# A change to a kernel

A Trainium2 kernel in raw Bass. Each change is traced through the code before it is run; then its result is given, and at the end why.

## The kernel

This version passes the check below. Parts that the changes do not touch are left out, as marked.

~~~python
import numpy as np
import concourse.bass as bass
from concourse import mybir
from contextlib import ExitStack
f32 = mybir.dt.float32
i32 = mybir.dt.int32
bf16 = mybir.dt.bfloat16
ALU = mybir.AluOpType
ACT = mybir.ActivationFunctionType
AX = mybir.AxisListType
P = 128
N = 3125
E = 103125
F = 128
NB = -(-N // P)
NP = NB * P
# ... lines 17 to 20 left out
NV = -(-((E + NB * (P - 1)) // P) // 16) * 16
ROWS = NV * P
PADHI = 30
ds = bass.ds
class Core:
    spent = []
    def __init__(self, nc, ctx):
        self.nc, self.ctx, self.sems = nc, ctx, []
        ctx.callback(self.retire)
    def retire(self):
        self.spent.extend(self.sems)
        if len(self.spent) > 110:
            self.nc.clear_and_free_semaphores(list(self.spent))
            self.nc.all_engine_barrier()
            self.spent.clear()
    def sb(self, name, shape, dt=f32):
        return self.ctx.enter_context(self.nc.sbuf_tensor(name, shape, dt))
    def sem(self, name):
        self.sems.append(self.nc.alloc_semaphore(name=name))
        return self.sems[-1]
    def psum(self, name, shape):
        return self.ctx.enter_context(self.nc.psum_tensor(name, shape, f32))
    def dram(self, name, shape, dt=f32):
        return self.nc.dram_tensor(name, shape, dt, kind="Internal").ap()
def constants(nc, top):
    k = {}
    k["ones"] = top.sb("ones", [P, P])
# ... lines 48 to 55 left out
    k["before"] = top.sb("before", [P, P])
    k["iota"] = top.sb("iota", [P, P])
    k["iota_bf"] = top.sb("iota_bf", [P, P], bf16)
    k["part"] = top.sb("part", [P, 1])
# ... lines 60 to 96 left out
def load_keys(nc, k, src_in, dst_in, src_col, key_col, lo_col, key_row, lo_row, ps):
    NT = -(-NC // P)
# ... lines 99 to 102 left out
        rows = c.sb("key_rows", [P, NT, P])
        rows_s = c.sb("src_rows", [P, NT, P])
# ... lines 105 to 163 left out
        self.nc, self.k, self.a, self.out, self.ps = nc, k, a, out, ps
# ... lines 165 to 172 left out
        self.bias = c.sb("term_bias", [P, 3, H])
        self.zeroed, self.weights = c.sem("zeroed"), c.sem("term_weights")
        self.arrived = [c.sem(f"attr_in{j}") for j in range(2)]
        self.rows_in = [c.sem(f"term_rows_in{j}") for j in range(2)]
        self.types_in = [c.sem(f"term_types_in{j}") for j in range(2)]
        self.hots, self.hidden = c.sem("type_hots"), c.sem("dist_hidden")
# ... lines 179 to 191 left out
    def load(self, sp, i, j, whole=True):
# ... lines 193 to 214 left out
        nc.vector.tensor_scalar(self.type_of[:, :], self.k["part"][:, :], float(-self.TYPE0), None, ALU.add).then_inc(self.zeroed, 1)
# ... lines 216 to 265 left out
def sort_edges(nc, k, key_col, lo_col, keys, rec, chunk_block, ps, scratch, tag, a, ends):
# ... lines 267 to 270 left out
    with ExitStack() as ctx:
# ... lines 272 to 278 left out
        with ExitStack() as ctx2:
# ... lines 280 to 283 left out
            hots = s.sem("hots" + tag)
# ... lines 285 to 300 left out
                        nc.vector.tensor_tensor(onehot_lo[:, j, :, :], k["iota"][:, None, :].to_broadcast([P, GC, P]),
                                                lo_col[:, ds(at, GC)].rearrange("p (c o) -> p c o", o=1).to_broadcast([P, GC, P]),
                                                ALU.is_equal)
                        nc.vector.tensor_tensor(onehot_hi[:, j, :, :], k["iota"][:, None, 0:NB].to_broadcast([P, GC, NB]),
                                                hi_col[:, ds(at, GC)].rearrange("p (c o) -> p c o", o=1).to_broadcast([P, GC, NB]),
                                                ALU.is_equal).then_inc(hots, 1)
# ... lines 307 to 320 left out
        with ExitStack() as ctx2:
# ... lines 322 to 325 left out
            first = s.sb("first" + tag, [P, NB])
# ... lines 327 to 346 left out
                nc.vector.tensor_tensor_scan(upto[:, :], k["ones"][:, 0:NB], chunks[:, :], 0.0, ALU.mult, ALU.add).then_inc(step, 1)
# ... lines 348 to 363 left out
                nc.tensor.matmul(ps[:, 1, 0:NB], k["ones"][:, :], hist[:, :], start=True, stop=True).then_inc(step, 1)
# ... lines 365 to 369 left out
                    last = nc.tensor.matmul(ps[0:1, 4 + j, 0:NV // 2], k["ones"][0:NB, 0:1],
                                            reached[:, j * (NV // 2):(j + 1) * (NV // 2)], start=True, stop=True)
                last.then_inc(step, 1)
        with ExitStack() as ctx2:
# ... lines 374 to 388 left out
            rows_in = [s.sem(f"rows_in{j}" + tag) for j in range(2)]
            hots = s.sem("one_hots" + tag)
# ... lines 391 to 428 left out
                    nc.vector.tensor_tensor(hot_lo[:, j, 0:n, :], k["iota"][:, None, :].to_broadcast([P, n, P]),
                                            lo_col[:, ds(at, n)].rearrange("p (c o) -> p c o", o=1).to_broadcast([P, n, P]), ALU.is_equal)
                    nc.vector.tensor_tensor(hot_hi[:, j, 0:n, :], k["iota"][:, None, 0:NB].to_broadcast([P, n, NB]),
                                            hi_col[:, ds(at, n)].rearrange("p (c o) -> p c o", o=1).to_broadcast([P, n, NB]), ALU.is_equal)
                    nc.vector.tensor_scalar(hot_lo_t[:, j, 0:n, :], lrow[:, j, 0:n, :], k["part"][:, 0:1], None, ALU.is_equal).then_inc(hots, 1)
                    for g in range(n):
                        last = nc.vector.scalar_tensor_tensor(junk[:, j, g, 0:P], krow[:, j, g, :], key_col[:, ds(at + g, 1)], k["before"][:, :],
                                                              ALU.is_equal, ALU.mult, accum_out=inside[:, j, g:g + 1])
# ... lines 437 to 441 left out
                        last = nc.vector.scalar_tensor_tensor(junk[:, j, g, P:P + NB], k["iota"][:, 0:NB], hi_col[:, ds(at + g, 1)], ps[:, 2 + (j * G + g) % 4, 0:NB],
                                                              ALU.is_equal, ALU.mult, accum_out=base[:, j, g:g + 1])
# ... lines 444 to 487 left out
                def step(i, j, n, ahead=0):
                    at = i * (2 * G) + j * G
                    pe.wait_ge(hots, i * 2 + (j + 1))
                    for g in range(n):
                        pe.wait_ge(copied, at + (g + 1))
                        nc.tensor.matmul(ps[:, 0, 0:NB], hot_lo[:, j, g, :], hot_hi[:, j, g, :],
                                         start=False, stop=True, skip_group_check=True).then_inc(counted, 1)
                        if g < ahead:
                            terms.turn(pe, i + j, 1 - j, g, ahead)
                        pe.wait_ge(chain, at + (g + 1))
                        nc.tensor.matmul(ps[:, 2 + (j * G + g) % 4, 0:NB], hot_lo_t[:, j, g, :], run[:, j, g, :],
                                         start=True, stop=True).then_inc(looked, 1)
                    for g in range(n):
                        terms.multiply(pe, i, j, g, n)
# ... lines 502 to 511 left out
                def step(i, j, n, before):
                    at = i * (2 * G) + j * G
                    for g in range(n):
                        act.wait_ge(counted, at + (g + 2))
                        nc.scalar.activation(run[:, j, g, :], ps[:, 0, 0:NB], ACT.Copy).then_inc(copied, 1)
                    if before:
                        for g in range(n):
                            act.wait_ge(sent[j][g], i * 16)
                    nc.scalar.activation(out[:, j, 0:n, 0:2], keys[:, ds(at, n), :], ACT.Copy).then_inc(packed, 1)
# ... lines 521 to 534 left out
                def step(i, j, n):
                    pool.wait_ge(placed, i * 10 + (5 * j + 5))
                    pool.wait_ge(packed, i * 2 + (j + 1))
                    pool.wait_ge(terms.kept, i * 2 + (j + 2))
                    pool.sem_inc(admitted, 1)
                    for g in range(n):
                        nc.gpsimd.indirect_dma_start(rec, bass.IndirectOffsetOnAxis(pos[:, j, g:g + 1], 0),
                                                     out[:, j, g, :], None).then_inc(sent[j][g], 16)
# ... lines 543 to 551 left out
def sorted_index(nc, k, rec, g, ps):
    NT = -(-NV // P)
    W = rec.shape[1]
    with ExitStack() as ctx:
# ... lines 556 to 571 left out
        def _(dve):
            dve.wait_ge(loaded, 16)
            nc.vector.tensor_copy(g["loc"][:, :], r[:, 0:NV, 1]).then_inc(split, 1)
# ... lines 575 to 587 left out
                nc.tensor.transpose(ps[0:w, t, 0:P], g["loc"][:, t * P:t * P + w], k["ident"][:, :])
                nc.tensor.transpose(ps[0:w, t, P:2 * P], g["src_f"][:, t * P:t * P + w], k["ident"][:, :]).then_inc(turned, 1)
HIDC = 32
def load_weights(nc, top, a, k, sums):
# ... lines 592 to 596 left out
    def part(name, c0, c1, src):
# ... lines 598 to 604 left out
    w["src0"] = top.sb("w_src0", [P, 2 * F])
    w["dst0"] = top.sb("w_dst0", [P, 2 * F])
    w["bias0"] = top.sb("w_bias0", [P, 2 * F])
# ... lines 608 to 651 left out
    with ExitStack() as ctx:
# ... lines 653 to 662 left out
        def _(act):
            for table in sums:
                act.dma_start(table.rearrange("(p t) f -> p t f", p=P), k["zeros"][:, None, :].to_broadcast([P, NB + 1, F])).then_inc(cleared, 16)
            act.wait_ge(cleared, 16 * len(sums))
    return w
def wide(ps):
    return ps[:, :, :].rearrange("p b n -> p (b n)")
SPANS = [(a, min(a + 512, NP)) for a in range(0, NP, 512)]
def load_nodes(nc, k, x_in, xt, ps):
    LAST = N - (NB - 1) * P
# ... lines 673 to 694 left out
def layernorm(nc, k, xt, out, ps, tag, relu=True):
    with ExitStack() as ctx:
# ... lines 697 to 719 left out
        def _(act):
# ... lines 721 to 724 left out
            nc.scalar.activation(root[:, :], ps[0:NB, 7, 0:P], ACT.Sqrt, bias=k["eps"][0:NB, 0:1]).then_inc(rooted, 1)
        @block.vector
        def _(dve):
# ... lines 728 to 732 left out
            for s, (a, b) in enumerate(SPANS):
                dve.wait_ge(returned, s + 1)
                if relu:
# ... lines 736 to 738 left out
def node_rows(nc, k, parts, width, bias, dest, ps, tag, dram=None):
    with ExitStack() as ctx:
        c = Core(nc, ctx)
        made = c.sem("rows_made" + tag)
        kept = c.sem("rows_kept" + tag)
        stored = c.sem("rows_stored" + tag)
        block = ctx.enter_context(nc.Block())
        @block.tensor
        def _(pe):
            for t in range(NB):
                if t >= 8:
                    pe.wait_ge(kept, t - 7)
                for n, (xt, w) in enumerate(parts):
                    last = nc.tensor.matmul(ps[:, t % 8, 0:width], xt[:, t * P:(t + 1) * P], w,
                                            start=n == 0, stop=n == len(parts) - 1)
                last.then_inc(made, 1)
        @block.vector
        def _(dve):
            for t in range(NB):
                dve.wait_ge(made, t + 1)
                if bias is None:
                    nc.vector.tensor_copy(dest[:, t, 0:width], ps[:, t % 8, 0:width]).then_inc(kept, 1)
                else:
                    nc.vector.tensor_tensor(dest[:, t, 0:width], ps[:, t % 8, 0:width], bias, ALU.add).then_inc(kept, 1)
        @block.sync
        def _(sp):
            if dram is not None:
                sp.wait_ge(kept, NB)
                sp.dma_start(dram.rearrange("(t p) f -> p t f", p=P), dest[:, :, 0:width]).then_inc(stored, 16)
                sp.wait_ge(stored, 16)
U = 8
ITERS = NV // (2 * U)
WORK = 7
def load_blocks(nc, chunk_block, at, n, most):
    return nc.values_load_multi_w_load_instructions(chunk_block[0:1, ds(at, n)], engines=[mybir.EngineType.PE],
                                                    min_val=0, max_val=most, skip_runtime_bounds_check_because=
                                                    "sort_edges counts the node blocks begun: 1 to NB, less one")[1]
def zero_accumulators(nc, k, ps):
# ... lines 777 to 787 stand in the diff
        relu = c.sb("relu" + tag, [P, 2, U, F])
# ... lines 789 to 828 stand in the diff
                                                     bass.IndirectOffsetOnAxis(idx[:, j, q:q + 1], 0)).then_inc(gathered[j][q], 16)
        @block.vector
# ... lines 831 to 859 stand in the diff
                        dot_att(i, j, m - 1)
# ... lines 861 to 924 stand in the diff
        rows = c.sb("acc_rows" + tag, [P, NP])
        out, ready, turned = c.sem("acc_out" + tag), c.sem("acc_ready" + tag), c.sem("acc_turned" + tag)
        block = ctx.enter_context(nc.Block())
        @block.vector
        def _(dve):
            if n_sums:
                nc.vector.tensor_copy(sums[:, :], wide(ps)[:, NP:NP + n_sums]).then_inc(out, 1)
            else:
                dve.sem_inc(out, 1)
            nc.vector.tensor_copy(rows[:, :], wide(ps)[:, 0:NP]).then_inc(out, 1)
            if scale is not None:
                dve.wait_ge(out, 2)
                scale(dve, rows, out)
            dve.wait_ge(turned, 1)
            nc.vector.tensor_copy(acc_t[:, :], wide(ps)[:, 0:NP])
        @block.tensor
        def _(pe):
            pe.wait_ge(out, 7 if scale is not None else 2)
            for t in range(NB):
                last = nc.tensor.transpose(wide(ps)[:, t * P:(t + 1) * P], rows[:, t * P:(t + 1) * P], k["ident"][:, :])
            last.then_inc(turned, 1)
def global_vector(nc, k, w, ht, glob, ps):
    with ExitStack() as ctx:
# ... lines 948 to 952 left out
        def _(dve):
            nc.vector.tensor_reduce(mean[:, :], ht[:, 0:N], AX.X, ALU.add).then_inc(meaned, 1)
# ... lines 955 to 961 left out
        def _(act):
            act.wait_ge(ready, 1)
            nc.scalar.activation(glob[:, :], ps[:, 0, 0:1], ACT.Relu, bias=w["glb_b"][:, 0:1])
def update_nodes(nc, k, w, ht, acc_t, sums, glob, ps, tag):
    with ExitStack() as ctx:
        c = Core(nc, ctx)
        bias = c.sb("msg_bias" + tag, [P, NB, F])
# ... lines 969 to 974 left out
        def _(dve):
            nc.vector.tensor_tensor(bias[:, :, :], w["msg_b2"][:, None, :].to_broadcast([P, NB, F]),
# ... lines 977 to 980 left out
            nc.vector.tensor_scalar(ht[:, :], ht[:, :], w["upd_b2"][:, 0:1], glob[:, 0:1], ALU.add, ALU.add).then_inc(moved, 1)
            dve.wait_ge(moved, 1)
            dve.wait_ge(new_made, 1)
            nc.vector.tensor_tensor(ht[:, :], ht[:, :], wide(ps)[:, 0:NP], ALU.add)
        @block.tensor
        def _(pe):
            pe.wait_ge(biased, 1)
            for t in range(NB):
                at = slice(t * P, (t + 1) * P)
                nc.tensor.matmul(wide(ps)[:, at], w["msg_w2"][:, :], acc_t[:, at], start=True, stop=False)
                last = nc.tensor.matmul(wide(ps)[:, at], bias[:, t, :], k["ident"][:, :], start=False, stop=True)
            last.then_inc(agg_made, 1)
            pe.wait_ge(agg_kept, 1)
            for a, b in SPANS:
                nc.tensor.matmul(wide(ps)[:, a:b], w["upd_w1h"][:, :], ht[:, a:b], start=True, stop=False)
# ... lines 996 to 1002 left out
        def _(act):
            act.wait_ge(hid_made, 1)
            nc.scalar.activation(hid[:, :], wide(ps)[:, 0:NP], ACT.Relu, bias=w["upd_b1"][:, 0:1]).then_inc(hid_kept, 1)
def add_into(nc, xt, terms, tag):
    with ExitStack() as ctx:
        c = Core(nc, ctx)
        added = c.sem("x_added" + tag)
        block = ctx.enter_context(nc.Block())
        @block.vector
        def _(dve):
            for n, term in enumerate(terms):
                if n:
                    dve.wait_ge(added, n)
                nc.vector.tensor_tensor(xt[:, :], xt[:, :], term, ALU.add).then_inc(added, 1)
STEPS0 = 2
def layer0(nc, k, w, g, table, xt, ps):
    with ExitStack() as ctx:
        c = Core(nc, ctx)
        ht = c.sb("ht0", [P, NP])
        glob = c.sb("glob", [P, 1])
        layernorm(nc, k, xt, ht, ps, "0")
        global_vector(nc, k, w, ht, glob, ps)
        for step in range(STEPS0):
# ... lines 1026 to 1035 stand in the diff
                sums = r.sb("att_sums" + tag, [P, NB])
                collect(nc, k, ps, acc_t, sums, NB, tag)
                update_nodes(nc, k, w, ht, acc_t, sums, glob, ps, tag)
        add_into(nc, xt, [ht[:, :]], "0")
TABLES = 4
VISITS = 5
POOLED = 79
DENSE = NV - POOLED * U
HALVES = ((0, NP // 2), (NP // 2, NP))
SWEEP = NP // 2
f16 = mybir.dt.float16
def neighbour_adds(nc, k, g, rows, sums, dense, ps, tag):
    with ExitStack() as ctx:
        c = Core(nc, ctx)
        srow = c.sb("src_rows" + tag, [P, 2, U * P])
        hot = c.sb("hot" + tag, [P, 2, U, P], bf16)
        equal = c.sb("equal" + tag, [P, 2, U, P], bf16)
# ... lines 1053 to 1055 left out
        idx = c.sb("idx" + tag, [P, 2, U], i32)
# ... lines 1057 to 1067 left out
        rows_in = [c.sem(f"rin{j}" + tag) for j in range(2)]
        locs_in = [c.sem(f"lin{j}" + tag) for j in range(2)]
        lifted, matched, shifted, placed = c.sem("lifted" + tag), c.sem("matched" + tag), c.sem("shifted" + tag), c.sem("placed" + tag)
        counted, kept, summed, made = c.sem("counted" + tag), c.sem("cnt_kept" + tag), c.sem("summed" + tag), c.sem("rows_made" + tag)
        numbered, divided = c.sem("numbered" + tag), c.sem("divided" + tag)
        located, spread, fetched, lined, joined = c.sem("located" + tag), c.sem("spread" + tag), c.sem("fetched" + tag), c.sem("lined" + tag), c.sem("joined" + tag)
# ... lines 1074 to 1077 left out
        CH = 2 * U
        HALF = U // 2
        LAST = POOLED // 2
# ... lines 1081 to 1085 left out
        def _(sp):
            def load(i, j):
                sp.dma_start(srow[:, j, :], g["src_row"][ds((i * CH + j * U) * P, U * P)].rearrange("(o n) -> o n", o=1)
                             .to_broadcast([P, U * P])).then_inc(rows_in[j], 16)
            def load_locs(i, j, h):
                sp.dma_start(locs[:, j, :], g["loc_row"][ds(dense_chunk(i, j, h) * P, VISITS * P)].rearrange("(o n) -> o n", o=1)
# ... lines 1092 to 1101 left out
            with sp.Fori(1, TURN) as i:
                both(i, 0)
            with sp.Fori(TURN, LAST) as i:
# ... lines 1105 to 1111 left out
        def _(dve):
            nc.vector.tensor_scalar(lift[:, :], g["src_f"][:, :], k["spare"][:, 0:1], None, ALU.subtract).then_inc(lifted, 1)
            dve.wait_ge(lifted, 1)
            def match(i, j, again):
                at = i * CH + j * U
                dve.wait_ge(rows_in[j], i * 16 + 16)
                if again:
                    dve.wait_ge(counted, i * 4 + (2 * j - 2))
                nc.vector.tensor_tensor(hot[:, j, :, :], k["iota"][:, None, :].to_broadcast([P, U, P]),
                                        g["loc"][:, ds(at, U)].rearrange("p (c o) -> p c o", o=1).to_broadcast([P, U, P]), ALU.is_equal)
                for q in range(U):
                    last = nc.vector.scalar_tensor_tensor(equal[:, j, q, :], srow[:, j, q * P:(q + 1) * P], g["src_f"][:, ds(at + q, 1)],
                                                          k["upto"][:, :], ALU.is_equal, ALU.mult, accum_out=left[:, j, q:q + 1])
                last.then_inc(matched, 1)
                dve.wait_ge(matched, i * 2 + (j + 1))
                nc.vector.scalar_tensor_tensor(moved_by[:, j, :], left[:, j, :], 1.0, lift[:, ds(at, U)], ALU.is_equal, ALU.mult).then_inc(shifted, 1)
            def place(i, j, again):
# ... lines 1129 to 1132 left out
                nc.vector.tensor_scalar(idx[:, j, :], moved_by[:, j, :], k["spare"][:, 0:1], None, ALU.add).then_inc(placed, 1)
            def take(i, j, h):
                dve.wait_ge(summed, i * 4 + (2 * j + h + 1))
                nc.vector.tensor_copy(out[:, j, h * HALF:(h + 1) * HALF, :].rearrange("p q f -> p (q f)"), ps[:, 6, :]).then_inc(made, 1)
            def locate(i, j, again):
# ... lines 1138 to 1140 left out
                nc.vector.tensor_scalar(turned[:, j, :], locs[:, j, :], k["part"][:, 0:1], None, ALU.is_equal).then_inc(located, 1)
            def line(i, j, h, visits, again):
                for v in visits:
                    if again:
                        dve.wait_ge(joined, i * VI + ((j - 1) * VISITS + v + 1))
                    nc.vector.tensor_scalar(wide_hot[:, v, :], upward[:, :], src_of[h][:, ds(dense_chunk(i, j, h) + v, 1)], None, ALU.is_equal).then_inc(spread, 1)
            def divide():
                nc.vector.tensor_copy(parts[:, :, 0, :], rows[:, :, :]).then_inc(divided, 1)
                dve.wait_ge(divided, 1)
                nc.vector.tensor_tensor(rest[:, :, :], rows[:, :, :], parts[:, :, 0, :], ALU.subtract).then_inc(divided, 1)
# ... lines 1151 to 1158 left out
            def step(i, j, h, again):
                match(i, j, again)
                locate(i, j, again)
                line(i, j, h, (0, 1), True)
                place(i, j, again)
                take(i, j, 0)
                line(i, j, h, (2, 3), True)
                take(i, j, 1)
                line(i, j, h, (4,), True)
# ... lines 1168 to 1192 left out
        def _(act):
            def keep(i, j, h, again):
                act.wait_ge(counted, i * 4 + (2 * j + h + 1))
                if again:
                    act.wait_ge(summed, i * 4 + (2 * j + h - 3))
# ... lines 1198 to 1203 left out
            def step(i, j, again):
                keep(i, j, 0, again)
                keep(i, j, 1, again)
                for v in range(VISITS):
                    edge(i, j, v, not again and j * VISITS + v < 2)
# ... lines 1209 to 1226 left out
        def _(pe):
# ... lines 1228 to 1236 left out
            def total(i, j, h, blocks, again):
# ... lines 1238 to 1244 left out
                last.then_inc(summed, 1)
# ... lines 1246 to 1270 left out
            def step(i, j, h, again, opens):
                blocks = load_blocks(nc, g["block"], i * CH + j * U, U, NB - 1)
                there = dense_blocks(i, j, h)
                count(i, j, 0, again)
                count(i, j, 1, again)
                visit(i, j, 0, there, opens, False)
                total(i, j, 0, blocks, True)
                visit(i, j, 1, there, False, False)
                total(i, j, 1, blocks, True)
                for v in range(2, VISITS):
                    visit(i, j, v, there, False, False)
            blocks = load_blocks(nc, g["block"], 0, U, NB - 1)
# ... lines 1283 to 1287 left out
            there = dense_blocks(0, 0, 0)
# ... lines 1289 to 1301 left out
            there = dense_blocks(LAST, 1, 1)
# ... lines 1303 to 1308 left out
            def step(i, j, again):
                pool.wait_ge(placed, i * 2 + (j + 1))
                for q in range(U):
                    if q % HALF == 0:
                        pool.wait_ge(made, i * 4 + (2 * j + q // HALF + 1))
                    if q >= TABLES:
                        pool.wait_ge(sent[j][q - TABLES], i * 16 + 16)
                    elif j == 1:
                        pool.wait_ge(sent[0][q + U - TABLES], i * 16 + 16)
                    elif again:
                        pool.wait_ge(sent[1][q + U - TABLES], i * 16)
                    pool.sem_inc(admitted, 1)
                    nc.gpsimd.indirect_dma_start(sums[q % TABLES], bass.IndirectOffsetOnAxis(idx[:, j, q:q + 1], 0),
                                                 out[:, j, q, :], None, compute_op=ALU.add).then_inc(sent[j][q], 16)
# ... lines 1323 to 1331 left out
def gather_sums(nc, k, sums, ps):
    with ExitStack() as ctx:
        c = Core(nc, ctx)
        part = c.sb("sums_in", [P, TABLES, NB, F])
# ... lines 1336 to 1353 left out
def gin_nodes(nc, k, w, ht, dense, acc_t, out, ps):
    with ExitStack() as ctx:
# ... lines 1356 to 1360 left out
        mixed, made, kept, step = c.sem("gin_mixed"), c.sem("gin_made"), c.sem("gin_kept"), c.sem("gin_steps")
        squared, rooted, cut, last_made = c.sem("gin_squared"), c.sem("gin_rooted"), c.sem("gin_cut"), c.sem("gin_last")
# ... lines 1363 to 1404 left out
def layer1(nc, k, w, g, sums, xt, ps):
    with ExitStack() as ctx:
        c = Core(nc, ctx)
        ht = c.sb("ht1", [P, NP])
# ... lines 1409 to 1411 left out
        with ExitStack() as rctx:
            rows = Core(nc, rctx).sb("rows1", [P, NB, F])
# ... lines 1414 to 1419 left out
def edge_products(nc, k, g, table, wide_row, here, width, got, spool, ps, tag, terms=None):
    with ExitStack() as ctx:
        c = Core(nc, ctx)
        extra = width - F
        idx = c.sb("idx" + tag, [P, 2, U], i32)
        there = c.sb("there" + tag, [P, 2, U, wide_row])
        rows = c.sb("locrows" + tag, [P, 2, U * P], bf16)
        hot_t = c.sb("hot_t" + tag, [P, 2, U * P])
        prod = c.sb("prod" + tag, [P, 2, U, F])
        indexed, admitted, hots, spread = c.sem("indexed" + tag), c.sem("adm" + tag), c.sem("hots" + tag), c.sem("spread" + tag)
        multiplied, summed = c.sem("multiplied" + tag), c.sem("headed" + tag)
        gathered = [[c.sem(f"gat{j}{q}" + tag) for q in range(U)] for j in range(2)]
        rows_in = [c.sem(f"rin{j}" + tag) for j in range(2)]
# ... lines 1433 to 1435 left out
        CH = 2 * U
        PR = U // 2
# ... lines 1438 to 1477 left out
        def _(dve):
# ... lines 1479 to 1485 left out
                nc.vector.tensor_scalar(hot_t[:, j, :], rows[:, j, :], k["part"][:, 0:1], None, ALU.is_equal).then_inc(hots, 1)
            def combine(i, j):
                at = i * CH + j * U
                def heads(m):
                    dve.wait_ge(multiplied, i * (2 * PR) + (2 * PR + j * PR + m + 1))
                    nc.vector.tensor_reduce(got[:, ds(at + 2 * m, 2), 0, :], prod[:, j, 2 * m:2 * m + 2, :].rearrange("p q (h d) -> p q h d", h=H),
                                            AX.X, ALU.add).then_inc(summed, 1)
                for m in range(PR):
                    for q in (2 * m, 2 * m + 1):
                        dve.wait_ge(gathered[j][q], i * 16 + 16)
                    dve.wait_ge(spread, i * (2 * PR) + (2 * PR + j * PR + m + 1))
                    bank = ps[:, WORK, 0:2 * width].rearrange("p (q f) -> p q f", q=2)
                    if extra:
                        nc.vector.tensor_copy(got[:, ds(at + 2 * m, 2), 1, :], bank[:, :, F:width])
                    nc.vector.tensor_tensor(prod[:, j, 2 * m:2 * m + 2, :], there[:, j, 2 * m:2 * m + 2, 0:F], bank[:, :, 0:F],
                                            ALU.mult).then_inc(multiplied, 1)
                    if m:
                        heads(m - 1)
                heads(PR - 1)
                nc.vector.tensor_copy(idx[:, j, :], g["src"][:, ds(at + CH, U)]).then_inc(indexed, 1)
# ... lines 1506 to 1515 left out
        def _(pe):
            pe.sem_inc(spread, 2 * PR)
            def target_rows(i, j):
                blocks = load_blocks(nc, g["block"], i * CH + j * U, U, NB - 1)
# ... lines 1520 to 1531 left out
def hgt_pass(nc, k, g, table, query, rec, low, ps):
    tag = "2"
    GROUPS = RING * LOOPS
    with ExitStack() as ctx:
        c = Core(nc, ctx)
        here = c.sb("here" + tag, [P, NB, F])
        idx = c.sb("idx" + tag, [P, RING, U], i32)
        there = c.sb("there" + tag, [P, RING, U, 2 * F])
        rows = c.sb("locrows" + tag, [P, 2, U * P], bf16)
        hot_t = c.sb("hot_t" + tag, [P, 2, U * P])
        hot_s = c.sb("hot_s" + tag, [P, 2, U, P])
        prod = c.sb("prod" + tag, [P, 2, U, F])
# ... lines 1544 to 1555 left out
        row_made, row_kept = c.sem("query_made" + tag), c.sem("query_kept" + tag)
        admitted, landed, hots, spread = c.sem("adm" + tag), c.sem("landed" + tag), c.sem("hots" + tag), c.sem("spread" + tag)
        multiplied, summed = c.sem("multiplied" + tag), c.sem("headed" + tag)
        scaled, masked, topped, turned = c.sem("rel_scaled" + tag), c.sem("masked" + tag), c.sem("topped" + tag), c.sem("most_turned" + tag)
        reduced, shifted, faded, weighed = c.sem("most_reduced" + tag), c.sem("shifted" + tag), c.sem("faded" + tag), c.sem("weighed" + tag)
        rescaled, placed, added, lowered = c.sem("rescaled" + tag), c.sem("msg_placed" + tag), c.sem("added" + tag), c.sem("lowered" + tag)
        prepared, starts = c.sem("prepared" + tag), c.sem("starts_spread" + tag)
        gathered = [[c.sem(f"fetched{j}_{q}_" + tag) for q in range(U)] for j in range(RING)]
        indexed = [c.sem(f"indexed{j}" + tag) for j in range(RING)]
        rows_in = [c.sem(f"rin{j}" + tag) for j in range(2)]
        rel_in = [c.sem(f"rel_in{j}" + tag) for j in range(2)]
        block = ctx.enter_context(nc.Block())
        CH = RING * U
# ... lines 1569 to 1606 left out
            nc.vector.tensor_scalar(empty[:, :], g["loc"][:, :], 0.0, -FAR, ALU.is_lt, ALU.mult).then_inc(prepared, 1)
# ... lines 1608 to 1614 left out
            nc.vector.tensor_tensor(passed[:, :, :], k["iota"][:, None, 0:NB].to_broadcast([P, GROUPS, NB]),
                                    begun_all[:, :].rearrange("p (n o) -> p n o", o=1).to_broadcast([P, GROUPS, NB]), ALU.is_lt).then_inc(prepared, 1)
# ... lines 1617 to 1621 left out
                nc.vector.tensor_scalar(hot_t[:, j % 2, :], rows[:, j % 2, :], k["part"][:, 0:1], None, ALU.is_equal).then_inc(hots, 1)
# ... lines 1623 to 1646 left out
                nc.vector.tensor_tensor(hot_s[:, j % 2, :, :], k["iota"][:, None, :].to_broadcast([P, U, P]),
                                        g["loc"][:, ds(i * CH + j * U, U)].rearrange("p (c o) -> p c o", o=1).to_broadcast([P, U, P]), ALU.is_equal)
# ... lines 1649 to 1691 left out
            def weigh(i, j, n):
                b = j % 2
                now = nc.values_load_multi_w_load_instructions(g["block"][0:1, ds(i * CH + j * U, 1)], engines=[mybir.EngineType.Activation],
                                                               min_val=0, max_val=NB - 1, skip_runtime_bounds_check_because=
                                                               "sort_edges counts the node blocks begun: 1 to NB, less one")[1]
                act.wait_ge(shifted, i * RING + (j + 1))
                if n is None or n >= 2:
                    act.wait_ge(added, i * RING + (j - 1))
                nc.scalar.activation(ex[:, b, :, :], dots[:, b, :, :], ACT.Exp, bias=shift[:, b:b + 1]).then_inc(weighed, 1)
                nc.scalar.activation(fade[:, b:b + 1], shift[:, 1 - b:2 - b], ACT.Exp, bias=shift[:, b:b + 1], scale=-1.0).then_inc(faded, 1)
                act.wait_ge(faded, i * RING + (j + 1))
                if n is None or n >= 1:
                    act.wait_ge(added, i * RING + j)
                acc = wide(ps)[:, ds(now[0] * F, F)]
                tot = wide(ps)[:, ds(now[0] * H + NP, H)]
                nc.scalar.activation(acc, acc, ACT.Copy, scale=fade[:, b:b + 1])
                nc.scalar.activation(tot, tot, ACT.Copy, scale=fade[:, b:b + 1]).then_inc(rescaled, 1)
# ... lines 1709 to 1725 left out
            nc.tensor.matmul(ps[:, WORK, 0:GROUPS], k["ones"][0:1, :], begun[:, :], start=True, stop=True).then_inc(starts, 1)
# ... lines 1727 to 1809 left out
            nc.vector.tensor_scalar(hot[:, :], kind[:, :], k["part"][0:T, 0:1], None, ALU.is_equal).then_inc(hotted, 1)
# ... lines 1811 to 1839 left out
        step, done = c.sem("elu_steps"), c.sem("elu_exp")
# ... lines 1841 to 1857 left out
        ht = c.sb("ht2", [P, NP])
# ... lines 1859 to 1886 left out
RING = 4
LOOPS = NV // (RING * U)
# ... lines 1889 to 1892 left out
def node_id_rows(nc, k, g, gid, ps):
    NT = -(-NV // P)
# ... lines 1895 to 1989 left out
            def combine(i, j, more):
                b = j % 2
                for m in range(PR):
                    for q in (2 * m, 2 * m + 1):
                        dve.wait_ge(gathered[j][q], i * 16 + 16)
                    dve.wait_ge(spread, i * (RING * PR) + (2 * PR + j * PR + m + 1))
                    bank = ps[:, m, 0:2 * WIDTH].rearrange("p (q f) -> p q f", q=2)
                    nc.vector.tensor_copy(kept[:, b, 2 * m:2 * m + 2, :], bank[:, :, F:WIDTH])
                    nc.vector.tensor_tensor(prod[:, b, 2 * m:2 * m + 2, :], there[:, j, 2 * m:2 * m + 2, :], bank[:, :, 0:F],
                                            ALU.mult).then_inc(multiplied, 1)
                if more:
                    nc.vector.tensor_copy(idx[:, j, :], src[:, ds(i * CC + (CC + j // 2), 1), b * U:(b + 1) * U].rearrange("p o s -> p (o s)")).then_inc(indexed, 1)
                dve.wait_ge(multiplied, i * (RING * PR) + (RING * PR + j * PR + PR))
                nc.vector.tensor_reduce(dots[:, b, :, :], prod[:, b, :, :].rearrange("p q (h d) -> p q h d", h=H), AX.X, ALU.add).then_inc(reduced, 1)
                dve.wait_ge(terms_in[b], i * (CC * 16) + (j // 2 * 16 + 16))
                dve.wait_ge(reduced, i * RING + (j + 1))
                nc.vector.scalar_tensor_tensor(dots[:, b, :, :], dots[:, b, :, :], float(DH) ** -0.5, term[:, b, :, 0:H], ALU.mult, ALU.add).then_inc(added, 1)
                dve.wait_ge(added, i * RING + (j + 1))
                nc.vector.tensor_tensor(dots[:, b, :, :], dots[:, b, :, :], kept[:, b, :, :], ALU.mult).then_inc(scaled, 1)
                dve.wait_ge(scaled, i * RING + (j + 1))
                dve.wait_ge(flipped, i * CC + (j // 2 + 1))
                nc.vector.tensor_tensor(score[:, j // 2 % 2, b * U * H:(b + 1) * U * H].rearrange("p (s h) -> p s h", h=H), dots[:, b, :, :],
                                        term[:, b, :, H:2 * H], ALU.add).then_inc(scored, 1)
# ... lines 2013 to 2270 left out
def scale_add_store(nc, k, xt, y, gamma, beta, out, ps):
    LAST = N - (NB - 1) * P
# ... lines 2273 to 2409 left out
~~~

## The check

Each version is built for the chip and then run in the instruction-level simulator with its race detector on. The run must end, and the outputs must be finite and agree with the reference within bounds. A version can fail by a data race, a semaphore race, a deadlock, NaN or inf, wrong values, a read of memory that it has not written, or a refusal by the build. The simulator fills memory that was never written with NaN and refuses most reads of bytes that still belong to an earlier tile. The race detector takes semaphore waits and drains, with what follows from them, as order. Queue order serves between TensorE's matmuls and transposes, except in the row-tile case below; on another engine it does not order a compute instruction's write after an earlier compute instruction's read, whatever the distance. It also counts as data races, when nothing orders them, two engines on one PSUM bank and 32-partition quadrant, reads included; two matmuls from different row tiles of one tiling mode into one bank and quadrant; and two Pool instructions in which different Q7 cores both read or both write the same 16 partitions, the cores being counted from each operand's start partition. A wait on an engine's compute instruction covers its earlier compute instructions. Most reads of SBUF or PSUM bytes last written under another tensor's name are refused, padding included.

## Change 1, to the kernel above

~~~diff
--- before.py
+++ after.py
@@ -777,11 +777,12 @@
     for b in range(WORK):
         last = nc.tensor.matmul(ps[:, b, :], k["zeros"][:, :], k["zeros4"][:, :], start=True, stop=True, skip_group_check=True)
     return last
-def attention_messages(nc, k, w, g, table, here, ps, tag):
-    with ExitStack() as ctx:
-        c = Core(nc, ctx)
-        idx = c.sb("idx" + tag, [P, 2, U], i32)
-        there = c.sb("there" + tag, [P, 2, U, 2 * F])
+def attention_messages(nc, k, w, g, table, ht, ps, tag):
+    with ExitStack() as ctx:
+        c = Core(nc, ctx)
+        here = c.sb("here" + tag, [P, NB, 2 * F])
+        idx = c.sb("idx" + tag, [P, RING, U], i32)
+        there = c.sb("there" + tag, [P, RING, U, 2 * F])
         rows = c.sb("locrows" + tag, [P, 2, U * P], bf16)
         hot_t = c.sb("hot_t" + tag, [P, 2, U * P])
         hot_s = c.sb("hot_s" + tag, [P, 2, U, P])
@@ -789,40 +790,41 @@
         prod = c.sb("prod" + tag, [P, 2, U, F])
         dot = c.sb("dot" + tag, [P, 2, U])
         att = c.sb("att" + tag, [P, 2, U])
-        indexed = [c.sem(f"indexed{j}" + tag) for j in range(2)]
+        row_made, row_kept = c.sem("dst_made" + tag), c.sem("dst_kept" + tag)
+        indexed = [c.sem(f"indexed{j}" + tag) for j in range(RING)]
         admitted, passed = c.sem("adm" + tag), c.sem("passed" + tag)
-        gathered = [[c.sem(f"gat{j}{q}" + tag) for q in range(U)] for j in range(2)]
+        gathered = [[c.sem(f"gat{j}{q}" + tag) for q in range(U)] for j in range(RING)]
         rows_in = [c.sem(f"rin{j}" + tag) for j in range(2)]
         hots = c.sem("hots" + tag)
         spread = c.sem("spread" + tag)
         summed, cut, dotted = c.sem("summed" + tag), c.sem("cut" + tag), c.sem("dotted" + tag)
         gated, weighted, added = c.sem("gated" + tag), c.sem("weighted" + tag), c.sem("added" + tag)
         block = ctx.enter_context(nc.Block())
-        CH = 2 * U
+        CH = RING * U
         PR = U // 2
         @block.sync
         def _(sp):
-            for j in range(2):
+            for j in range(RING):
                 sp.dma_start(idx[:, j, :], g["src"][:, j * U:(j + 1) * U]).then_inc(indexed[j], 16)
-            with sp.Fori(0, ITERS) as i:
-                for j in range(2):
-                    sp.wait_ge(hots, i * 2 + (j + 1))
-                    sp.dma_start(rows[:, j, :], g["loc_row"][ds((i * CH + j * U) * P, U * P)].rearrange("(o n) -> o n", o=1)
-                                 .to_broadcast([P, U * P])).then_inc(rows_in[j], 16)
+            with sp.Fori(0, LOOPS) as i:
+                for j in range(RING):
+                    sp.wait_ge(hots, i * RING + (j + 1))
+                    sp.dma_start(rows[:, j % 2, :], g["loc_row"][ds((i * CH + j * U) * P, U * P)].rearrange("(o n) -> o n", o=1)
+                                 .to_broadcast([P, U * P])).then_inc(rows_in[j % 2], 16)
                     for q in range(U):
                         sp.wait_ge(gathered[j][q], i * 16 + 16)
                     sp.sem_inc(passed, 1)
                     sp.dma_start(idx[:, j, :], g["src"][:, ds(i * CH + (CH + j * U), U)]).then_inc(indexed[j], 16)
-            for j in range(2):
-                sp.wait_ge(indexed[j], 16 * (ITERS + 1))
+            for j in range(RING):
+                sp.wait_ge(indexed[j], 16 * (LOOPS + 1))
         @block.gpsimd
         def _(pool):
-            with pool.Fori(0, ITERS) as i:
-                for j in range(2):
+            with pool.Fori(0, LOOPS) as i:
+                for j in range(RING):
                     pool.wait_ge(indexed[j], i * 16 + 16)
                     for q in range(U):
                         if q % 2 == 0:
-                            pool.wait_ge(cut, i * CH // 2 + (j * PR + q // 2 + 1))
+                            pool.wait_ge(cut, i * RING * PR + (j * PR + q // 2 + 1))
                         pool.wait_ge(dotted, i * CH + (j * U + q + 1))
                         pool.sem_inc(admitted, 1)
                         nc.gpsimd.indirect_dma_start(there[:, j, q, :], None, table,
@@ -831,29 +833,34 @@
         def _(dve):
             dve.sem_inc(hots, 2)
             dve.sem_inc(dotted, CH)
+            for t in range(NB):
+                dve.wait_ge(row_made, t + 1)
+                nc.vector.tensor_tensor(here[:, t, :], ps[:, t % 7, 0:2 * F], w["bias0"][:, :], ALU.add).then_inc(row_kept, 1)
             def hot_nodes(i, j):
-                dve.wait_ge(rows_in[j], i * 16 + 16)
-                dve.wait_ge(spread, i * (2 * PR) + (j * PR + PR))
-                nc.vector.tensor_scalar(hot_t[:, j, :], rows[:, j, :], k["part"][:, 0:1], None, ALU.is_equal).then_inc(hots, 1)
+                dve.wait_ge(rows_in[j % 2], i * (RING // 2 * 16) + (j // 2 * 16 + 16))
+                dve.wait_ge(spread, i * (RING * PR) + (j * PR))
+                nc.vector.tensor_scalar(hot_t[:, j % 2, :], rows[:, j % 2, :], k["part"][:, 0:1], None, ALU.is_equal).then_inc(hots, 1)
             def dot_att(i, j, m):
-                dve.wait_ge(summed, i * (2 * PR) + (j * PR + m + 1))
+                dve.wait_ge(summed, i * (RING * PR) + (j * PR + m + 1))
+                if m == 0:
+                    dve.wait_ge(gated, i * RING + (j + 1))
                 for q in (2 * m, 2 * m + 1):
-                    nc.vector.scalar_tensor_tensor(prod[:, j, q, :], there[:, j, q, F:2 * F], 0.0, w["att_w2"][:, :],
-                                                   ALU.max, ALU.mult, accum_out=dot[:, j, q:q + 1]).then_inc(dotted, 1)
+                    nc.vector.scalar_tensor_tensor(prod[:, j % 2, q, :], there[:, j, q, F:2 * F], 0.0, w["att_w2"][:, :],
+                                                   ALU.max, ALU.mult, accum_out=dot[:, j % 2, q:q + 1]).then_inc(dotted, 1)
             def weigh(i, j, m):
                 if m == 0:
-                    dve.wait_ge(gated, i * 2 + (j + 1))
+                    dve.wait_ge(gated, i * RING + (j + 3))
                     dve.wait_ge(added, i * CH + (j * U + U))
                 for q in (2 * m, 2 * m + 1):
-                    nc.vector.tensor_scalar(hot_s[:, j, q, :], k["iota"][:, :], g["loc"][:, ds(i * CH + (j * U + q), 1)],
-                                            att[:, j, q:q + 1], ALU.is_equal, ALU.mult).then_inc(weighted, 1)
+                    nc.vector.tensor_scalar(hot_s[:, j % 2, q, :], k["iota"][:, :], g["loc"][:, ds(i * CH + (j * U + q), 1)],
+                                            att[:, j % 2, q:q + 1], ALU.is_equal, ALU.mult).then_inc(weighted, 1)
             def combine(i, j, before, after):
                 for m in range(PR):
                     if before is not None:
                         weigh(*before, m)
                     for q in (2 * m, 2 * m + 1):
                         dve.wait_ge(gathered[j][q], i * 16 + 16)
-                    dve.wait_ge(spread, i * (2 * PR) + (2 * PR + j * PR + m + 1))
+                    dve.wait_ge(spread, i * (RING * PR) + (2 * PR + j * PR + m + 1))
                     pair = there[:, j, 2 * m:2 * m + 2, :].rearrange("p q f -> p (q f)")
                     nc.vector.tensor_tensor(pair, pair, ps[:, WORK, :], ALU.add).then_inc(summed, 1)
                     if m:
@@ -861,64 +868,74 @@
                     if m == 1 and after is not None:
                         hot_nodes(*after)
                 dot_att(i, j, PR - 1)
+            def step(i, j, n):
+                return (i + (j + n) // RING, (j + n) % RING)
             hot_nodes(0, 0)
-            combine(0, 0, None, (0, 1))
-            with dve.Fori(0, ITERS - 1) as i:
-                combine(i, 1, (i, 0), (i + 1, 0))
-                combine(i + 1, 0, (i, 1), (i + 1, 1))
-            combine(ITERS - 1, 1, (ITERS - 1, 0), None)
+            for j in range(RING):
+                combine(0, j, (0, j - 1) if j else None, step(0, j, 1))
+            with dve.Fori(1, LOOPS - 1) as i:
+                for j in range(RING):
+                    combine(i, j, step(i, j, -1), step(i, j, 1))
+            for j in range(RING):
+                combine(LOOPS - 1, j, step(LOOPS - 1, j, -1), (LOOPS - 1, j + 1) if j + 1 < RING else None)
             for m in range(PR):
-                weigh(ITERS - 1, 1, m)
+                weigh(LOOPS - 1, RING - 1, m)
         @block.scalar
         def _(act):
-            act.sem_inc(cut, 2 * PR)
-            def step(i, j):
-                act.wait_ge(added, i * CH + (j * U + U))
-                for m in range(PR):
-                    act.wait_ge(summed, i * (2 * PR) + (j * PR + m + 1))
-                    nc.scalar.activation(relu[:, j, 2 * m:2 * m + 2, :], there[:, j, 2 * m:2 * m + 2, 0:F], ACT.Relu).then_inc(cut, 1)
-                act.wait_ge(dotted, i * CH + (CH + j * U + U))
-                nc.scalar.activation(att[:, j, :], dot[:, j, :], ACT.Sigmoid, bias=w["att_b2"][:, 0:1]).then_inc(gated, 1)
-            with act.Fori(0, ITERS) as i:
-                for j in range(2):
-                    step(i, j)
+            act.sem_inc(cut, RING * PR)
+            act.sem_inc(gated, 2)
+            with act.Fori(0, LOOPS) as i:
+                for j in range(RING):
+                    act.wait_ge(added, i * CH + (j * U + U))
+                    for m in range(PR):
+                        act.wait_ge(summed, i * (RING * PR) + (j * PR + m + 1))
+                        nc.scalar.activation(relu[:, j % 2, 2 * m:2 * m + 2, :], there[:, j, 2 * m:2 * m + 2, 0:F], ACT.Relu).then_inc(cut, 1)
+                    act.wait_ge(dotted, i * CH + (CH + j * U + U))
+                    nc.scalar.activation(att[:, j % 2, :], dot[:, j % 2, :], ACT.Sigmoid, bias=w["att_b2"][:, 0:1]).then_inc(gated, 1)
         @block.tensor
         def _(pe):
             pe.sem_inc(spread, 2 * PR)
-            pe.sem_inc(added, CH)
+            pe.sem_inc(added, 2 * U)
+            for t in range(NB):
+                if t >= 7:
+                    pe.wait_ge(row_kept, t - 6)
+                nc.tensor.matmul(ps[:, t % 7, 0:2 * F], ht[:, t * P:(t + 1) * P], w["dst0"][:, :], start=True, stop=True).then_inc(row_made, 1)
+            pe.wait_ge(row_kept, NB)
             zero_accumulators(nc, k, ps)
-            def target_pair(i, j, m, blocks):
-                if not isinstance(i, int) or i + j + m:
-                    pe.wait_ge(summed, i * (2 * PR) + (j * PR + m))
+            def target_pair(i, j, m, blocks, first):
+                if not first:
+                    pe.wait_ge(summed, i * (RING * PR) + (j * PR + m))
                 for q in (2 * m, 2 * m + 1):
-                    last = nc.tensor.matmul(ps[:, WORK, (q % 2) * 2 * F:(q % 2 + 1) * 2 * F], hot_t[:, j, q * P:(q + 1) * P],
+                    last = nc.tensor.matmul(ps[:, WORK, (q % 2) * 2 * F:(q % 2 + 1) * 2 * F], hot_t[:, j % 2, q * P:(q + 1) * P],
                                             here[:, :, :].rearrange("p t f -> p (t f)")[:, ds(blocks[q] * (2 * F), 2 * F)],
                                             start=True, stop=True, skip_group_check=True)
                 last.then_inc(spread, 1)
             def add_pair(i, j, m, blocks):
                 for q in (2 * m, 2 * m + 1):
                     pe.wait_ge(weighted, i * CH + (j * U + q + 1))
-                    nc.tensor.matmul(wide(ps)[:, ds(blocks[q] * F, F)], hot_s[:, j, q, :], relu[:, j, q, :],
+                    nc.tensor.matmul(wide(ps)[:, ds(blocks[q] * F, F)], hot_s[:, j % 2, q, :], relu[:, j % 2, q, :],
                                      start=False, stop=True, skip_group_check=True)
-                    nc.tensor.matmul(wide(ps)[:, ds(blocks[q] + NP, 1)], hot_s[:, j, q, :], k["ones"][:, 0:1],
+                    nc.tensor.matmul(wide(ps)[:, ds(blocks[q] + NP, 1)], hot_s[:, j % 2, q, :], k["ones"][:, 0:1],
                                      start=False, stop=True, skip_group_check=True).then_inc(added, 1)
             def half_step(now, before):
                 if now is not None:
                     blocks = load_blocks(nc, g["block"], now[0] * CH + now[1] * U, U, NB - 1)
-                    pe.wait_ge(hots, now[0] * 2 + (now[1] + 3))
+                    pe.wait_ge(hots, now[0] * RING + (now[1] + 3))
                 for m in range(PR):
                     if now is not None:
-                        target_pair(*now, m, blocks)
+                        target_pair(*now, m, blocks, before is None and m == 0)
                     if before is not None and m == 0:
                         blocks_before = load_blocks(nc, g["block"], before[0] * CH + before[1] * U, U, NB - 1)
                     if before is not None:
                         add_pair(*before, m, blocks_before)
             half_step((0, 0), None)
-            with pe.Fori(0, ITERS - 1) as i:
-                half_step((i, 1), (i, 0))
-                half_step((i + 1, 0), (i, 1))
-            half_step((ITERS - 1, 1), (ITERS - 1, 0))
-            half_step(None, (ITERS - 1, 1))
+            for j in range(1, RING):
+                half_step((0, j), (0, j - 1))
+            with pe.Fori(1, LOOPS) as i:
+                half_step((i, 0), (i - 1, RING - 1))
+                for j in range(1, RING):
+                    half_step((i, j), (i, j - 1))
+            half_step(None, (LOOPS - 1, RING - 1))
 def collect(nc, k, ps, acc_t, sums, n_sums, tag, scale=None):
     with ExitStack() as ctx:
         c = Core(nc, ctx)
@@ -1026,10 +1043,9 @@
             tag = f"0{step}"
             with ExitStack() as rctx:
                 r = Core(nc, rctx)
-                here = r.sb("here" + tag, [P, NB, 2 * F])
-                node_rows(nc, k, [(ht, w["src0"][:, :])], 2 * F, None, here, ps, tag + "a", dram=table)
-                node_rows(nc, k, [(ht, w["dst0"][:, :])], 2 * F, w["bias0"][:, :], here, ps, tag + "b")
-                attention_messages(nc, k, w, g, table, here, ps, tag)
+                rows = r.sb("src_rows" + tag, [P, NB, 2 * F])
+                node_rows(nc, k, [(ht, w["src0"][:, :])], 2 * F, None, rows, ps, tag + "a", dram=table)
+            attention_messages(nc, k, w, g, table, ht, ps, tag)
             with ExitStack() as rctx:
                 r = Core(nc, rctx)
                 acc_t = r.sb("acc_t" + tag, [P, NP])
~~~

### Trace

1. The diff in order:
 - Signature and buffers: `ht` replaces `here`. `here` is allocated inside, and `idx` and `there` get RING = 4 slots. New semaphores are `row_made` and `row_kept`; `indexed` and `gathered` grow to four slots; CH becomes 32.
 - Sync: four slots, LOOPS trips, `rows` and `rows_in` by `j % 2`.
 - Pool: four slots, `cut` and `dotted` counts.
 - Vector: a projection evacuation loop from banks `t % 7`, altered waits in `hot_nodes`, `dot_att` and `weigh`, and new peeling.
 - Scalar: `cut` preset RING * PR and `gated` preset 2.
 - Tensor: projection matmuls, `added` preset 2 * U, a `first` flag, new peeling.
 - `layer0`: `rows` is freed before the call, and the second `node_rows` is gone.

2. Sizes. E + 25·127 = 106300, over 128 gives 830, rounded up to NV = 832. So LOOPS = 26, and 26·32 = 832 exactly. PR = 4. Write n = 4i + j for the group. RING and LOOPS are module globals defined later in the file but before any call runs.

3. New projection. Matmul t writes `ps[:, t % 7, 0:2 * F]`, 256 fp32 columns inside one bank. At t = 7 the wait is `row_kept` ≥ 1, which is the evacuation of t = 0 from bank 0. At t = 24 it is ≥ 18, the evacuation of t = 17 from bank 3. Vector waits `row_made` t + 1. `pe.wait_ge(row_kept, NB)` stands before `zero_accumulators`, so zeroing of banks 0 to 6 follows every read, and the later matmul reads of `here` follow every write. WORK is bank 7, untouched by the projection. The add has one PSUM input, legal for Vector. All 25 slices of `here` are written under its own name.

4. Does freeing `src_rows` early leave a DMA reading it? `node_rows` has `sp.wait_ge(stored, 16)` before its block closes, so the DRAM table has landed and the tensor is no longer in use.

5. Sync. The `rows` buffer for n was last read by `hot_nodes(n-2)`. With preset 2, that makes `hots` = 2 + (n-2) + 1 = n + 1, the value waited for. `rows_in[j % 2]` gets 16 per group of that parity. For i = 1, j = 2 the wait is 32 + 32 = 64, and parity-0 groups 0, 2, 4, 6 give 64. Two loads on one semaphore cannot overlap, since the second waits for a conversion that consumed the first.

6. Pool. Slot j was last used by group n - 4. `cut` after its pair m is 16 + 4(n-4) + m + 1 = 4n + m + 1, as waited. `dotted` after its q is 32 + 8(n-4) + q + 1 = 8n + q + 1, as waited. `idx[:, j, :]` is reloaded only after all eight `gathered[j][q]` reach i·16 + 16, and Pool waits `indexed[j]` before reusing it. At the end `16 * (LOOPS + 1)` = 432 matches one initial load plus 26 reloads.

7. `hot_nodes` now waits `spread` ≥ 4n, where the old form was 4n + 4. Buffer parity was last read by group n - 2, whose completion is 8 + 4(n-2) + 4 = 4n + 4. The printed wait therefore does not cover it. Is `hot_t` overwritten early? For n ≥ 1 the call sits in `combine(n-1)` at m == 1, after a wait on `spread` ≥ 8 + 4(n-1) + 2 = 4n + 6 on the same engine. That exceeds 4n + 4, so group n - 2 is finished. `hot_nodes(0, 0)` has no earlier reader. The weakened wait is redundant.

8. `dot` by parity: Scalar's sigmoid of n - 2 makes `gated` 2 + (n-2) + 1 = n + 1, the wait at m == 0. `weigh` waits n + 3, the sigmoid of n itself. `att` of parity is overwritten by Scalar after `dotted` ≥ 32 + 8n + 8. Those dots follow `weigh(n-2)`, which runs in `combine(n-1)`, so the earlier reads are covered.

9. `hot_s` and `relu` by parity: `added` after group n - 2 is 16 + 8(n-2) + 8 = 8n + 8, waited by both `weigh` and Scalar. Tensor reads `relu` after `weighted`, which follows `gated`, which follows Scalar's earlier activations. Each link is a wait on a completed instruction.

10. WORK bank. Tensor waits `summed` ≥ 4n + m before pair m, that is, all previous adds done. The flag skips only group 0, m = 0. Vector waits `spread` ≥ 8 + 4n + m + 1. The bank is never shared at one time.

11. Peeling. Vector does groups 0 to 3, then i = 1 to 24, then i = 25, and finally `weigh(25, 3)`. At i = 1, j = 0, `step(i, j, -1)` gives (0, 3), and `step(24, 3, 1)` gives (25, 0). Tensor does groups 0 to 3, then i = 1 to 25, then adds (25, 3). Every group appears once on each engine.

12. Cycles. Sync at n waits for gather n, which needs dots and cuts of n - 4. Those need rows up to n - 3 at the latest, already loaded. `weigh(n-1, 0)` needs sigmoid n - 1, whose dots end `combine(n-1)`, and adds of n - 3, issued in half-step n - 2. Tensor's add of (n-1, m) needs only `weigh(n-1, m)`, which Vector issues before asking for spread (n, m). No cycle closes.

13. Index reload at the last trip reads `g["src"]` columns 832 to 863, where the old reach was 847. Its width and fill are in left-out lines. `hgt_pass` has the same four-slot `idx`, but its reload is left out as well, so nothing printed shows an overrun.

14. Space. `there` grows 16 KiB, and `here` only moves. The block's own buffers total about 95 KiB, and the resident total cannot be formed. Semaphores in this block are about 50, with at most 110 spent.

15. Weighing: every count but the weakened `spread` wait of `hot_nodes` matches its slot distance. The riskiest access is the `hot_t` overwrite under the weakened wait, closed by `dve.wait_ge(spread, ...)` in `combine` at m == 1. The remaining doubt is the unseen width of `g["src"]` and the space total. The forecast is a pass.

Verdict before the run: it passes the check (chance of passing: 80 in 100).

### Result

The version passed the check. It also gave the right result on a Trainium2 chip.

## Why change 1 passed

A near version failed with a data race:

~~~text
RaceCondition: Single-core race (core 0)
WRITE(prod00) without proper synchronization with prior op WRITE(prod00) which is DVE instruction #3897, but this WRITE is only synchronized with DVE instructions through #3896.
[cut]
~~~

From that version to this one:

~~~diff
--- before.py
+++ after.py
@@ -788,5 +788,5 @@
         hot_s = c.sb("hot_s" + tag, [P, 2, U, P])
         relu = c.sb("relu" + tag, [P, 2, U, F])
-        prod = c.sb("prod" + tag, [P, 2, F])
+        prod = c.sb("prod" + tag, [P, 2, U, F])
         dot = c.sb("dot" + tag, [P, 2, U])
         att = c.sb("att" + tag, [P, 2, U])
@@ -846,5 +846,5 @@
                     dve.wait_ge(gated, i * RING + (j + 1))
                 for q in (2 * m, 2 * m + 1):
-                    nc.vector.scalar_tensor_tensor(prod[:, q % 2, :], there[:, j, q, F:2 * F], 0.0, w["att_w2"][:, :],
+                    nc.vector.scalar_tensor_tensor(prod[:, j % 2, q, :], there[:, j, q, F:2 * F], 0.0, w["att_w2"][:, :],
                                                    ALU.max, ALU.mult, accum_out=dot[:, j % 2, q:q + 1]).then_inc(dotted, 1)
             def weigh(i, j, m):
~~~

The easiest place to break is the scratch output `prod` in `dot_att`. The rule, from the check's text and the message, is that Vector queue order alone does not order two overlapping writes.

In the near version, `prod[:, q % 2, :]` makes pair m reuse pair m-1's slots. Before `dot_att(n, 1)` the Vector waits reach only `summed` ≥ 4n + 2, the pair-1 add. That add is issued before `dot_att(n, 0)`. The `spread` wait for pair 2 follows Tensor's wait on the same add. The first `prod` write comes directly after that add. This fits the message: the prior write is #3897, but synchronization reaches #3896. The exact pair is likely, since the message does not name the second write.

Here `prod[:, j % 2, q, :]` gives each q its own slot, so reuse is two groups away, n = 4i + j. Sigmoid n-2 runs after all eight dots of that group. `dve.wait_ge(gated, i * RING + (j + 1))` asks for n + 1, exactly its count with the preset 2. For n ≥ 1 the earlier `dve.wait_ge(gated, i * RING + (j + 3))` in `weigh` of n-1 already asks for n + 2, so it covers the same writes.

The trace in hindsight. The forecast was right, but no step tests `prod`. Step 8 traces the `gated` count that also protects it, though only for `dot` and `att`; step 15 names `hot_t` as riskiest. Step 8's n + 1 recounts correctly, and the `weigh` wait already reaches n + 2.

Step 14 is false in "about 95 KiB": the block's buffers sum to 95,488 bytes, 93.25 KiB. Steps 13 and 14 rested on left-out lines for the width of `g["src"]` and the resident total; the pass settles both doubts, and the chip result agrees. The other counts hold, among them 4n + 6 against 4n + 4 for `hot_t`, and 432 for the index loads.

To carry over. When a change deepens a pipeline in raw Bass, list every scratch output too, even one that nobody reads, and find for each slot reuse a wait that covers the previous write on the same Vector queue. A wait on an instruction issued before that write does not.
